# A change to a kernel

A Trainium2 kernel in raw Bass. Each change is traced through the code before it is run; then its result is given, and at the end why.

## The kernel

This version passes the check below. Lines that stand in the diff are not repeated here, as marked.

~~~python
from contextlib import ExitStack
import concourse.bass as bass
from concourse import mybir
F32 = mybir.dt.float32
BF16 = mybir.dt.bfloat16
U32 = mybir.dt.uint32
ALU = mybir.AluOpType
ACT = mybir.ActivationFunctionType
AX_X = mybir.AxisListType.X
PATCH = 16
TOPK = 2
EPS = 1e-5
MASKED = -1.0e10
OTHER_IMAGE = -1.0e30
TABLES = "natural_log_exp_and_others"
WARM = 8
# ... lines 17 to 33 stand in the diff
        def sem(name):
            return ctx.enter_context(nc.semaphore(name))
        def bc(ap, shape):
            return ap.to_broadcast(shape)
        xk = sb("xk", [P, HALVES, CH, HT])
        tokwb_sb = sb("tokwb_sb", [P, CH * D + 1])
        tokw_sb = tokwb_sb[:, 0:CH * D].rearrange("p (c d) -> p c d", c=CH)
        tok_b = tokwb_sb[:, CH * D:CH * D + 1]
        small_sb = sb("small_sb", [D, small.shape[1]])
# ... lines 43 to 51 stand in the diff
        cenb = sb("cenb", [D + 1, D])
        mask = sb("mask", [TT, TT])
        iota_e = sb("iota_e", [TT, E])
        eps_t = sb("eps_t", [TT, 1])
        one_t = sb("one_t", [P, 1])
        zeros = sb("zeros", [P, 512], BF16)
        sel = sb("sel", [P, PAIRS // 2, 2, D])
        gcen = sb("gcen", [D, D])
        a2 = sb("a2", [P, 2, D])
        wv2 = sb("wv2", [P, D])
        betac = sb("betac", [TT, D])
        gate_c = sb("gate_c", [D, E])
        w1c = sb("w1c", [P, PAIRS, F])
        hT = sb("hT", [P, HALVES, HT])
        tT = sb("tT", [P, HALVES, HT])
        nsmax = sb("nsmax", [TT, HALVES, NT])
        e_sb = sb("e_sb", [TT, HALVES, NT, TT])
        ssum = sb("ssum", [TT, HALVES, NT])
        srec = sb("srec", [TT, HALVES, NT])
        vs = sb("vs", [TT, HALVES, NT, D])
        sq = sb("sq", [TT, HALVES, 3, NT, D])
        var = sb("var", [TT, HALVES, 3, NT])
        lnv = sb("lnv", [TT, HALVES, 3, NT])
        rstd = sb("rstd", [TT, HALVES, 3, NT])
        y1d = sb("y1d", [TT, HALVES, NT, 2, D])
        yb = sb("yb", [TT, HALVES, NT, D])
        y1T = sb("y1T", [P, HALVES, HT])
        top = sb("top", [TT, HALVES, NT, 8])
        topi = sb("topi", [TT, HALVES, NT, 8], U32)
        gd = sb("gd", [TT, HALVES, NT])
        gw = sb("gw", [TT, HALVES, NT, TOPK])
        gden = sb("gden", [TT, HALVES, NT])
        hot = sb("hot", [TT, HALVES, NT, TOPK, E])
        g = sb("g", [TT, HALVES, NT, 2, D])
        gT = sb("gT", [P, HALVES, HT])
        xg = sb("xg", [P, HALVES, PAIRS, HT])
        hid = sb("hid", [F, HALVES, E, HT])
        moe = sb("moe", [P, HALVES, HT])
        y3 = sb("y3", [TT, HALVES, NT, D])
        fin = sb("fin", [TT, HALVES, NT, D])
        banks = ctx.enter_context(nc.psum_tensor("banks", [P, 8, 512], F32))
        def tiles(bank, width):
            return banks[0:TT, bank, 0:NT * width].rearrange("p (t d) -> p t d", t=NT)
        p_a, p_wv, p_cgc, p_betac = banks[:, 5, 0:D], banks[:, 6, 0:D], banks[:, 7, 0:D], banks[0:TT, 7, D:2 * D]
        p_h = [banks[:, b, 0:HT] for b in (0, 4)]
        p_t = [banks[:, b, 0:HT] for b in (1, 5)]
# ... lines 98 to 104 stand in the diff
        p_gT = [banks[:, b, 0:HT] for b in (4, 7)]
# ... lines 106 to 112 stand in the diff
        zeros_ready, filled, consts, cenb_ready, g_zero, sel_ready = (
            sem(n) for n in ("zeros_ready", "filled", "consts", "cenb_ready", "g_zero", "sel_ready"))
        gcen_ready, a_psum, wv_psum, cgc_psum = (sem(n) for n in ("gcen_ready", "a_psum", "wv_psum", "cgc_psum"))
        a_ready, wv_ready, cgc_ready = sem("a_ready"), sem("wv_ready"), sem("cgc_ready")
        gate_psum, gate_ready, w1_psum, w1_ready = (
            sem(n) for n in ("gate_psum", "gate_ready", "w1_psum", "w1_ready"))
        h_psum, h_ready, t_psum, t_ready = sem("h_psum"), sem("h_ready"), sem("t_psum"), sem("t_ready")
        s_psum, smax_ready, e_ready, srec_ready = sem("s_psum"), sem("smax_ready"), sem("e_ready"), sem("srec_ready")
        v_psum, vs_ready, y_psum = sem("v_psum"), sem("vs_ready"), sem("y_psum")
        sq_ready = [sem(f"sq_ready{k}") for k in range(3)]
        var_ready = [sem(f"var_ready{k}") for k in range(3)]
        ln_ready = [sem(f"ln_ready{k}") for k in range(3)]
        rstd_ready = [sem(f"rstd_ready{k}") for k in range(3)]
        y1_ready, yb_ready, yT_psum, yT_ready = sem("y1_ready"), sem("yb_ready"), sem("yT_psum"), sem("yT_ready")
        lg_psum, top_ready, topi_ready = sem("lg_psum"), sem("top_ready"), sem("topi_ready")
        gd_ready, ge_ready, gden_ready, gw0_ready, gw_ready = (
            sem(n) for n in ("gd_ready", "ge_ready", "gden_ready", "gw0_ready", "gw_ready"))
# ... lines 130 to 151 stand in the diff
            nc.gpsimd.memset(ident[:, :], 0.0).then_inc(filled, 1)
            nc.gpsimd.memset(mask[:, :], 0.0).then_inc(filled, 1)
            nc.gpsimd.memset(cenb[:, :], -1.0 / D).then_inc(filled, 1)
            nc.gpsimd.memset(eps_t[:, :], EPS).then_inc(consts, 1)
            nc.gpsimd.memset(one_t[:, :], 1.0).then_inc(consts, 1)
            nc.gpsimd.iota(iota_e[:, :], pattern=[[1, E]], base=0, channel_multiplier=0,
                           allow_small_or_imprecise_dtypes=True).then_inc(consts, 1)
            pool.wait_ge(filled, 4)
            nc.gpsimd.affine_select(out=cen2, in_=cen2, compare_op=ALU.not_equal, fill=1.0 - 1.0 / D,
                                    base=0, pattern=[[-1, D]], channel_multiplier=1).then_inc(filled, 1)
            nc.gpsimd.affine_select(out=mask[:, :], in_=mask[:, :], compare_op=ALU.is_gt, fill=MASKED * SCALE,
                                    base=0, pattern=[[-1, TT]], channel_multiplier=1).then_inc(filled, 1)
            nc.gpsimd.affine_select(out=ident[:, :], in_=ident[:, :], compare_op=ALU.not_equal, fill=1.0,
                                    base=0, pattern=[[-1, TT]], channel_multiplier=1).then_inc(consts, 1)
            pool.wait_ge(filled, 6)
            nc.gpsimd.affine_select(out=cen2, in_=cen2, compare_op=ALU.not_equal, fill=1.0 - 1.0 / D,
                                    base=-D, pattern=[[-1, D]], channel_multiplier=1).then_inc(consts, 1)
            nc.gpsimd.affine_select(out=mask[:, 0:N], in_=mask[:, 0:N], compare_op=ALU.is_ge, fill=OTHER_IMAGE,
                                    base=N - 1, pattern=[[0, N]], channel_multiplier=-1).then_inc(consts, 1)
            nc.gpsimd.affine_select(out=mask[:, N:TT], in_=mask[:, N:TT], compare_op=ALU.is_ge, fill=OTHER_IMAGE,
                                    base=-N, pattern=[[0, N]], channel_multiplier=1).then_inc(consts, 1)
            nc.gpsimd.affine_select(out=cenb[:, :], in_=cenb[:, :], compare_op=ALU.not_equal, fill=1.0 - 1.0 / D,
                                    base=0, pattern=[[-1, D]], channel_multiplier=1).then_inc(cenb_ready, 1)
            pool.wait_ge(cenb_ready, 1)
            nc.gpsimd.memset(cenb[D:D + 1, :], 1.0 / D).then_inc(cenb_ready, 1)
            pool.wait_ge(cenb_ready, 2)
            nc.gpsimd.memset(g[:, :, :, :, :], 0.0).then_inc(g_zero, 1)
            nc.gpsimd.memset(sel[:, :, :, :], 0.0).then_inc(sel_ready, 1)
            for r in range(2):
                pool.wait_ge(sel_ready, r + 1)
                nc.gpsimd.affine_select(out=sel[:, :, :, :], in_=sel[:, :, :, :], compare_op=ALU.not_equal, fill=1.0,
                                        base=-(D + 2) * r, pattern=[[-4, PAIRS // 2], [-1, 2], [0, D]],
                                        channel_multiplier=1).then_inc(sel_ready, 1)
        @block.scalar
        def _(act):
            def tokens(h):
                act.wait_ge(h_psum, h + 1)
                nc.scalar.activation(hT[:, h, :], p_h[h], ACT.Identity, bias=tok_b).then_inc(h_ready, 1)
            def exps(h):
                act.wait_ge(smax_ready, h + 1)
# ... lines 192 to 204 stand in the diff
            def w1_copy(k):
                act.wait_ge(w1_psum, k + 1)
                nc.scalar.copy(w1c[:, PG * k:PG * (k + 1), :].rearrange("p a f -> p (a f)"), p_w1[k]).then_inc(w1_ready, 1)
            def gate_exp(h):
                act.wait_ge(gd_ready, h + 1)
                nc.scalar.activation(gw[:, h, :, 1], gd[:, h, :], ACT.Exp).then_inc(ge_ready, 1)
            def gT_copy(h):
                act.wait_ge(gT_psum, h + 1)
                nc.scalar.copy(gT[:, h, :], p_gT[h]).then_inc(gT_ready, 1)
            def relu(h, p):
                act.wait_ge(hid_psum, h * PAIRS + p + 1)
# ... lines 216 to 233 stand in the diff
            nc.scalar.activation(a2[:, :, :], bc(p_a.unsqueeze(1), [P, 2, D]), ACT.Copy, scale=SCALE).then_inc(a_ready, 1)
            act.wait_ge(tokw_in, 16)
            tokens(0)
            exps(0)
# ... lines 238 to 281 stand in the diff
                dve.wait_ge(t_psum, h + 1)
                nc.vector.tensor_copy(tT[:, h, :], p_t[h]).then_inc(t_ready, 1)
# ... lines 284 to 299 stand in the diff
                nc.vector.tensor_tensor(y1d[:, h, :, :, :], bc(p_y[h].unsqueeze(2), shape),
                                        bc(rstd[:, h, 0, :].unsqueeze(2).unsqueeze(3), shape),
                                        ALU.mult).then_inc(y1_ready, 1)
            def y1_beta(h):
# ... lines 304 to 311 stand in the diff
                dve.wait_ge(top_ready, NT * (h + 1))
# ... lines 313 to 318 stand in the diff
                nc.vector.tensor_tensor(hot[:, h, :, :, :], bc(iota_e[:, :].unsqueeze(1).unsqueeze(1), shape),
                                        bc(topi[:, h, :, 0:TOPK].unsqueeze(3), shape),
                                        ALU.is_equal).then_inc(hot_ready, 1)
                dve.wait_ge(gden_ready, h + 1)
                nc.vector.reciprocal(gw[:, h, :, 0], gden[:, h, :]).then_inc(gw0_ready, 1)
                dve.wait_ge(gw0_ready, h + 1)
                nc.vector.tensor_tensor(gw[:, h, :, 1], gw[:, h, :, 1], gw[:, h, :, 0], ALU.mult).then_inc(gw_ready, 1)
                dve.wait_ge(gw_ready, h + 1)
                dve.wait_ge(hot_ready, h + 1)
                nc.vector.tensor_tensor(hot[:, h, :, :, :], hot[:, h, :, :, :],
                                        bc(gw[:, h, :, :].unsqueeze(3), shape), ALU.mult).then_inc(hotw_ready, 1)
                dve.wait_ge(hotw_ready, h + 1)
                dve.wait_ge(g_zero, 1)
                twice = [TT, NT, 2, E]
                nc.vector.tensor_tensor(g[:, h, :, :, 0:E], bc(hot[:, h, :, 0, :].unsqueeze(2), twice),
                                        bc(hot[:, h, :, 1, :].unsqueeze(2), twice), ALU.add).then_inc(g_ready, 1)
# ... lines 335 to 405 stand in the diff
                pe.wait_ge(x_in[h][j], 16)
                for c in range(*X_PARTS[j]):
                    half = slice(D * (c % 2), D * (c % 2 + 1))
                    mm = nc.tensor.matmul(p_h[h][half, :], tokw_sb[:, c, :], xk[:, h, c, :],
                                          start=(c < 2), stop=(c >= CH - 2))
                if j == len(X_PARTS) - 1:
                    mm.then_inc(h_psum, 1)
            def mask_scores(h):
                nc.tensor.matmul(p_s[h], ident[:, :], bc(mask[:, :].unsqueeze(1), [TT, NT, TT]),
                                 start=True, stop=False, skip_group_check=True)
            def project(h):
                pe.wait_ge(h_ready, h + 1)
                nc.tensor.matmul(p_t[h], a2[:, :, :].rearrange("p a d -> p (a d)"), hT[:, h, :],
                                 start=True, stop=True).then_inc(t_psum, 1)
            def scores(h):
                pe.wait_ge(t_ready, h + 1)
                for t in range(NT):
                    cols = slice(TT * t, TT * (t + 1))
                    mm = nc.tensor.matmul(p_s[h][:, t, :], hT[:, h, cols], tT[:, h, cols],
                                          start=False, stop=True, skip_group_check=True)
                mm.then_inc(s_psum, 1)
            def value_rows(h):
                for t in range(NT):
                    mm = nc.tensor.matmul(p_v[h][:, t, :], hT[:, h, TT * t:TT * (t + 1)], wv2[:, :],
                                          start=True, stop=True)
                mm.then_inc(v_psum, 1)
            def residual(h):
                for t in range(NT):
                    nc.tensor.matmul(p_y[h][:, t, :], hT[:, h, TT * t:TT * (t + 1)], cen2,
                                     start=(t == 0), stop=False, skip_group_check=True)
            def attend(h):
                pe.wait_ge(vs_ready, h + 1)
                for t in range(NT):
                    mm = nc.tensor.matmul(p_y[h][:, t, :], e_sb[:, h, t, :], vs[:, h, t, :],
                                          start=False, stop=True, skip_group_check=True)
                mm.then_inc(y_psum, 1)
            def y1_transpose(h):
                pe.wait_ge(y1_ready, h + 1)
                for t in range(NT):
                    mm = nc.tensor.transpose(p_yT[h][:, TT * t:TT * (t + 1)],
                                             y1d[:, h, t, :, :].rearrange("p a d -> p (a d)"), ident[:, :])
                mm.then_inc(yT_psum, 1)
            def w1_centre(k):
                for r in range(2):
                    mm = nc.tensor.matmul(p_w1[k][D * r:D * (r + 1), :], cenb[:, :],
                                          w1x_v[:, r, PG * k:PG * (k + 1), :].rearrange("k p f -> k (p f)"),
                                          start=True, stop=True)
                mm.then_inc(w1_psum, 1)
            def logits(h):
                pe.wait_ge(yT_ready, h + 1)
                for t in range(NT):
                    mm = nc.tensor.matmul(p_lg[h][:, t, :], y1T[0:D, h, TT * t:TT * (t + 1)], gate_c[:, :],
                                          start=True, stop=True)
                mm.then_inc(lg_psum, 1)
            def gates_transpose(h):
                pe.wait_ge(g_ready, h + 1)
                for t in range(NT):
                    mm = nc.tensor.transpose(p_gT[h][:, TT * t:TT * (t + 1)],
                                             g[:, h, t, :, :].rearrange("p r k -> p (r k)"), ident[:, :])
                mm.then_inc(gT_psum, 1)
            def gates_spread(h, j):
                i = h * PAIRS + 2 * j
                pe.wait_ge(gT_ready, h + 1)
                if i:
                    pe.wait_ge(xg_ready, i)
                for r in range(2):
                    rows = slice(D * r, D * (r + 1))
                    nc.tensor.matmul(p_gb[r], sel[rows, j, :, :].rearrange("k a d -> k (a d)"), gT[rows, h, :],
                                     start=True, stop=True).then_inc(gb_psum, 1)
            def gates_spread_first(p):
                pe.wait_ge(g_ready, 1)
                for t in range(NT):
                    for r in range(2):
                        e = 2 * p + r
                        mm = nc.tensor.matmul(p_gb[p][D * r:D * (r + 1), TT * t:TT * (t + 1)],
                                              bc(g[:, 0, t, 0, e:e + 1], [TT, D]), ident[:, :], start=True, stop=True)
                mm.then_inc(gb_psum, 1)
            def experts_in(h, p):
                i = h * PAIRS + p
                pe.wait_ge(xg_ready, i + 1)
                if i >= RING:
                    pe.wait_ge(hid_ready, i - RING + 1)
                for r in range(2):
                    rows = slice(D * r, D * (r + 1))
                    mm = nc.tensor.matmul(p_hid[:, 2 * (p % RING) + r, :], w1c[rows, p, :], xg[rows, h, p, :],
                                          start=True, stop=True)
                mm.then_inc(hid_psum, 1)
            def experts_out(h, p):
                pe.wait_ge(hid_ready, h * PAIRS + p + 1)
                for r in range(2):
                    e = 2 * p + r
                    mm = nc.tensor.matmul(p_moe[h][D * r:D * (r + 1), :], w2_sb[:, e, :], hid[:, h, e, :],
                                          start=(p == 0), stop=(p == PAIRS - 1))
                if p == PAIRS - 1:
# ... lines 500 to 510 stand in the diff
                for _ in range(n):
                    nc.tensor.matmul(banks[:, bank, :], zeros[:, 0:P], zeros[:, :], start=True, stop=True)
            pe.wait_ge(zeros_ready, 1)
            keep_warm(WARM, 4)
            pe.wait_ge(consts, 7)
            pe.wait_ge(small_in, 16)
            for r in range(2):
                mm = nc.tensor.matmul(p_a[D * r:D * (r + 1), :], wq, wk, start=True, stop=True)
            mm.then_inc(a_psum, 1)
            for r in range(2):
                mm = nc.tensor.matmul(p_wv[D * r:D * (r + 1), :], wv, cen2[0:D, :], start=True, stop=True)
# ... lines 522 to 531 stand in the diff
            pe.wait_ge(a_ready, 1)
            project(0)
            pe.wait_ge(wv_ready, 1)
            value_rows(0)
            scores(0)
            residual(0)
# ... lines 538 to 594 stand in the diff
            gates_spread(1, 1)
            experts_out(1, 0)
            experts_in(1, 2)
            experts_in(1, 3)
            gates_spread(1, 2)
            combine(0)
            experts_out(1, 1)
            experts_out(1, 2)
            experts_in(1, 4)
            experts_in(1, 5)
            gates_spread(1, 3)
            experts_bias(1)
            experts_out(1, 3)
            experts_out(1, 4)
            experts_in(1, 6)
            experts_in(1, 7)
            experts_out(1, 5)
# ... lines 612 to 617 stand in the diff
    from concourse.bass_utils import run_bass_kernel_spmd
    a = {k: np.asarray(v) for k, v in inputs.items()}
    x = a["x"]
    B, C, H, W = x.shape
    nh, nw = H // PATCH, W // PATCH
    D, K = a["L0_tok_W"].shape
    E, _, F = a["L0_ffn_w1"].shape
# ... lines 625 to 631 stand in the diff
    tok_b = np.pad(a["L0_tok_b"], (0, 128 - D))
# ... lines 633 to 643 stand in the diff
    args = [nc.dram_tensor(k, v.shape, mybir.dt.from_np(v.dtype), kind="ExternalInput").ap()
            for k, v in arrays.items()]
    out = nc.dram_tensor("out", (B, nh * nw, D), F32, kind="ExternalOutput").ap()
    vit_tower(nc, *args, out)
    r = run_bass_kernel_spmd(nc, [arrays], core_ids=[0])
    return r.results[0]["out"]
~~~

## The check

Each version is built for the chip and then run in the instruction-level simulator with its race detector on. The run must end, and the outputs must be finite and agree with the reference within bounds. A version can fail by a data race, a semaphore race, a deadlock, NaN or inf, wrong values, a read of memory that it has not written, or a refusal by the build. The simulator fills memory that was never written with NaN and refuses most reads of bytes that still belong to an earlier tile.

## Change 1, to the kernel above

~~~diff
--- before.py
+++ after.py
@@ -17,17 +17,17 @@
 def vit_tower(nc: bass.Bass, x_kt, tokw, small, w1x, w2, out):
     P, HALVES, CH, HT = x_kt.shape
     D = small.shape[0]
-    F, E = w2.shape[0], w2.shape[1] // D
+    F, E = w2.shape[0], w2.shape[1] // D - 1
     PAIRS = E // 2
     N = out.shape[1]
     TT = 2 * N
     NT = HT // TT
     SCALE = float(D) ** -0.5
     RING, GB = 2, 2
-    WG = 2
-    PG = PAIRS // WG
+    PG = 2
+    WG = PAIRS // PG
     assert P == 2 * D == F and NT * TT == HT and out.shape[0] * N == HALVES * HT and CH % 2 == 0
-    assert w1x.shape[0] == D + 1 and PG * F == 512
+    assert w1x.shape[0] == D + 1
     with ExitStack() as ctx:
         def sb(name, shape, dt=F32):
             return ctx.enter_context(nc.sbuf_tensor(name, shape, dt))
@@ -43,9 +43,9 @@
         w1x_sb = sb("w1x_sb", [D + 1, E * F + E])
         w1x_v = w1x_sb[:, 0:E * F].rearrange("k (r p f) -> k r p f", r=2, p=PAIRS)
         gatex = w1x_sb[:, E * F:E * F + E]
-        w2_sb = sb("w2_sb", [F, E, D])
-        wq, wk, wv, b2 = (small_sb[:, D * k:D * (k + 1)] for k in range(4))
-        gamma, beta = (small_sb[:, 4 * D + k:4 * D + k + 1] for k in range(2))
+        w2_sb = sb("w2_sb", [F, E + 1, D])
+        wq, wk, wv = (small_sb[:, D * k:D * (k + 1)] for k in range(3))
+        gamma, beta = (small_sb[:, 3 * D + k:3 * D + k + 1] for k in range(2))
         ident = sb("ident", [TT, TT])
         cc2 = sb("cc2", [P, 2, D])
         cen2, cgc2 = cc2[:, 0, :], cc2[:, 1, :]
@@ -98,7 +98,7 @@
         p_s = [tiles(b, TT) for b in (2, 6)]
         p_v = [tiles(b, D) for b in (3, 7)]
         p_gate = banks[0:D, 1, 0:E]
-        p_w1 = [banks[:, b, :] for b in (2, 3)]
+        p_w1 = [banks[:, b, 0:PG * F] for b in (3, 0, 1, 4)]
         p_y = [tiles(b, D) for b in (0, 7)]
         p_yT = [banks[:, b, 0:HT] for b in (1, 7)]
         p_lg = [tiles(b, E) for b in (2, 7)]
@@ -106,7 +106,8 @@
         p_gb = [banks[:, b, 0:HT] for b in (5, 6)]
         p_hid = banks[:, 0:4, 0:HT]
         p_moe = [banks[:, b, 0:HT] for b in (4, 7)]
-        p_cc = [tiles(b, 2 * D) for b in (4, 5)]
+        p_cc = [tiles(b, 2 * D) for b in (4, 5, 6)]
+        ENDS = ((0, 0, NT, p_cc[0]), (1, 0, NT // 2, p_cc[1]), (1, NT // 2, NT, p_cc[2]))
         X_PARTS = tuple((c, c + 2) for c in range(0, CH, 2))
         x_in = [[sem(f"x_in{h}{c}") for c in range(len(X_PARTS))] for h in range(HALVES)]
         tokw_in, small_in, w1_in, w2_in = (sem(n) for n in ("tokw_in", "small_in", "w1_in", "w2_in"))
@@ -130,22 +131,22 @@
         hot_ready, hotw_ready, g_ready, gT_psum, gT_ready = (
             sem(n) for n in ("hot_ready", "hotw_ready", "g_ready", "gT_psum", "gT_ready"))
         gb_psum, xg_ready, hid_psum, hid_ready = sem("gb_psum"), sem("xg_ready"), sem("hid_psum"), sem("hid_ready")
-        moe_psum, moe_ready, cc_psum = sem("moe_psum"), sem("moe_ready"), sem("cc_psum")
+        moe_psum, moe_lo_ready, moe_hi_ready, cc_psum = (
+            sem(n) for n in ("moe_psum", "moe_lo_ready", "moe_hi_ready", "cc_psum"))
         y3_ready, fin_ready, out_done = sem("y3_ready"), sem("fin_ready"), sem("out_done")
         out_v = out.rearrange("b n d -> (b n) d").rearrange("(h t p) d -> h p t d", h=HALVES, t=NT)
         block = ctx.enter_context(nc.Block())
         @block.sync
         def _(sp):
-            sp.dma_start(tokwb_sb[:, :], tokw).then_inc(tokw_in, 16)
             for h in range(HALVES):
                 for j, (c0, c1) in enumerate(X_PARTS):
                     sp.dma_start(xk[:, h, c0:c1, :], x_kt[:, h, c0:c1, :]).then_inc(x_in[h][j], 16)
             sp.dma_start(w1x_sb[:, :], w1x).then_inc(w1_in, 16)
             sp.dma_start(w2_sb[:, :, :].rearrange("f e d -> f (e d)"), w2).then_inc(w2_in, 16)
-            for h in range(HALVES):
-                sp.wait_ge(fin_ready, h + 1)
-                sp.dma_start(out_v[h], fin[:, h, :, :]).then_inc(out_done, 16)
-            sp.wait_ge(out_done, 16 * HALVES)
+            for k, (h, t0, t1, _) in enumerate(ENDS):
+                sp.wait_ge(fin_ready, k + 1)
+                sp.dma_start(out_v[h][:, t0:t1, :], fin[:, h, t0:t1, :]).then_inc(out_done, 16)
+            sp.wait_ge(out_done, 16 * len(ENDS))
         @block.gpsimd
         def _(pool):
             nc.gpsimd.memset(cen2, -1.0 / D).then_inc(filled, 1)
@@ -192,13 +193,32 @@
                 for t in range(NT):
                     nc.scalar.activation(e_sb[:, h, t, :], p_s[h][:, t, :], ACT.Exp, bias=nsmax[:, h, t:t + 1],
                                          accum_out=ssum[:, h, t:t + 1]).then_inc(e_ready, 1)
-            def squares(h, k, src):
-                nc.scalar.activation(sq[:, h, k, :, :], src, ACT.Square, scale=D ** -0.5).then_inc(sq_ready[k], 1)
-            def inverse_deviation(h, k):
-                act.wait_ge(var_ready[k], h + 1)
-                nc.scalar.activation(lnv[:, h, k, :], var[:, h, k, :], ACT.Ln, bias=eps_t[:, :]).then_inc(ln_ready[k], 1)
-                act.wait_ge(ln_ready[k], h + 1)
-                nc.scalar.activation(rstd[:, h, k, :], lnv[:, h, k, :], ACT.Exp, scale=-0.5).then_inc(rstd_ready[k], 1)
+            def squares1(h):
+                act.wait_ge(y_psum, h + 1)
+                nc.scalar.activation(sq[:, h, 0, :, :], p_y[h], ACT.Square, scale=D ** -0.5).then_inc(sq_ready[0], 1)
+            def squares2(k):
+                h, t0, t1, cc = ENDS[k]
+                act.wait_ge(cc_psum, k + 1)
+                nc.scalar.activation(sq[:, h, 1, t0:t1, :], cc[:, t0:t1, 0:D], ACT.Square,
+                                     scale=D ** -0.5).then_inc(sq_ready[1], 1)
+            def squares3(k):
+                h, t0, t1, _ = ENDS[k]
+                act.wait_ge(y3_ready, k + 1)
+                nc.scalar.activation(sq[:, h, 2, t0:t1, :], y3[:, h, t0:t1, :], ACT.Square,
+                                     scale=D ** -0.5).then_inc(sq_ready[2], 1)
+            def inverse_deviation(i, k, h, t0, t1):
+                act.wait_ge(var_ready[i], k + 1)
+                nc.scalar.activation(lnv[:, h, i, t0:t1], var[:, h, i, t0:t1], ACT.Ln,
+                                     bias=eps_t[:, :]).then_inc(ln_ready[i], 1)
+                act.wait_ge(ln_ready[i], k + 1)
+                nc.scalar.activation(rstd[:, h, i, t0:t1], lnv[:, h, i, t0:t1], ACT.Exp,
+                                     scale=-0.5).then_inc(rstd_ready[i], 1)
+            def values(h):
+                act.wait_ge(srec_ready, h + 1)
+                act.wait_ge(v_psum, h + 1)
+                for t in range(NT):
+                    ins = nc.scalar.activation(vs[:, h, t, :], p_v[h][:, t, :], ACT.Copy, scale=srec[:, h, t:t + 1])
+                ins.then_inc(vs_ready, 1)
             def yT_copy(h):
                 act.wait_ge(yT_psum, h + 1)
                 nc.scalar.activation(y1T[:, h, :], p_yT[h], ACT.Identity, bias=one_t[:, :]).then_inc(yT_ready, 1)
@@ -216,18 +236,18 @@
                 slot = 2 * (p % RING)
                 nc.scalar.activation(hid[:, h, 2 * p:2 * p + 2, :], p_hid[:, slot:slot + 2, :],
                                      ACT.Relu).then_inc(hid_ready, 1)
-            def moe_copy(h):
+            def moe_copy(k):
+                h, t0, t1, _ = ENDS[k]
+                cols = slice(TT * t0, TT * t1)
                 act.wait_ge(moe_psum, h + 1)
-                nc.scalar.copy(moe[D:P, h, :], p_moe[h][D:P, :]).then_inc(moe_ready, 1)
-            def squares1(h):
-                act.wait_ge(y_psum, h + 1)
-                squares(h, 0, p_y[h])
-            def squares2(h):
-                act.wait_ge(cc_psum, h + 1)
-                squares(h, 1, p_cc[h][:, :, 0:D])
-            def squares3(h):
-                act.wait_ge(y3_ready, h + 1)
-                squares(h, 2, y3[:, h, :, :])
+                nc.scalar.copy(moe[D:P, h, cols], p_moe[h][D:P, cols]).then_inc(moe_hi_ready, 1)
+            def inverse1(h):
+                inverse_deviation(0, h, h, 0, NT)
+            def inverse2(k):
+                inverse_deviation(1, k, *ENDS[k][0:3])
+            def inverse3(k):
+                inverse_deviation(2, k, *ENDS[k][0:3])
+            act.dma_start(tokwb_sb[:, :], tokw).then_inc(tokw_in, 16)
             act.dma_start(small_sb[:, :], small).then_inc(small_in, 16)
             nc.scalar.preload_act_table_set(TABLES)
             act.wait_ge(a_psum, 1)
@@ -238,44 +258,51 @@
             tokens(1)
             act.wait_ge(consts, 7)
             squares1(0)
-            inverse_deviation(0, 0)
+            inverse1(0)
+            exps(1)
             w1_copy(0)
-            yT_copy(0)
-            exps(1)
             gate_exp(0)
             w1_copy(1)
+            values(1)
+            w1_copy(2)
+            w1_copy(3)
+            squares1(1)
+            inverse1(1)
             gT_copy(0)
             relu(0, 0)
             relu(0, 1)
-            squares1(1)
+            yT_copy(1)
             relu(0, 2)
             relu(0, 3)
-            inverse_deviation(1, 0)
+            gate_exp(1)
             relu(0, 4)
-            yT_copy(1)
             relu(0, 5)
-            gate_exp(1)
+            gT_copy(1)
             relu(0, 6)
             relu(0, 7)
-            gT_copy(1)
             relu(1, 0)
+            relu(1, 1)
             moe_copy(0)
-            relu(1, 1)
             relu(1, 2)
             relu(1, 3)
             squares2(0)
             relu(1, 4)
-            inverse_deviation(0, 1)
+            inverse2(0)
             relu(1, 5)
             relu(1, 6)
             squares3(0)
             relu(1, 7)
-            inverse_deviation(0, 2)
+            inverse3(0)
             moe_copy(1)
+            moe_copy(2)
             squares2(1)
-            inverse_deviation(1, 1)
+            squares2(2)
+            inverse2(1)
+            inverse2(2)
             squares3(1)
-            inverse_deviation(1, 2)
+            squares3(2)
+            inverse3(1)
+            inverse3(2)
         @block.vector
         def _(dve):
             def t_copy(h):
@@ -284,16 +311,24 @@
             def softmax_max(h):
                 dve.wait_ge(s_psum, h + 1)
                 nc.vector.tensor_reduce(nsmax[:, h, :], p_s[h], AX_X, ALU.max, negate=True).then_inc(smax_ready, 1)
-            def values(h):
+            def sums_inverse(h):
                 dve.wait_ge(e_ready, NT * (h + 1))
                 nc.vector.reciprocal(srec[:, h, :], ssum[:, h, :]).then_inc(srec_ready, 1)
+            def values(h):
                 dve.wait_ge(srec_ready, h + 1)
                 dve.wait_ge(v_psum, h + 1)
                 nc.vector.tensor_tensor(vs[:, h, :, :], p_v[h], bc(srec[:, h, :].unsqueeze(2), [TT, NT, D]),
                                         ALU.mult).then_inc(vs_ready, 1)
-            def variance(h, k):
-                dve.wait_ge(sq_ready[k], h + 1)
-                nc.vector.tensor_reduce(var[:, h, k, :], sq[:, h, k, :, :], AX_X, ALU.add).then_inc(var_ready[k], 1)
+            def variance1(h):
+                dve.wait_ge(sq_ready[0], h + 1)
+                nc.vector.tensor_reduce(var[:, h, 0, :], sq[:, h, 0, :, :], AX_X, ALU.add).then_inc(var_ready[0], 1)
+            def variance(i, k):
+                h, t0, t1, _ = ENDS[k]
+                dve.wait_ge(sq_ready[i], k + 1)
+                nc.vector.tensor_reduce(var[:, h, i, t0:t1], sq[:, h, i, t0:t1, :], AX_X, ALU.add).then_inc(var_ready[i], 1)
+            def yT_copy(h):
+                dve.wait_ge(yT_psum, h + 1)
+                nc.vector.tensor_scalar(y1T[:, h, :], p_yT[h], 1.0, None, ALU.add).then_inc(yT_ready, 1)
             def norm1_out(h):
                 dve.wait_ge(rstd_ready[0], h + 1)
                 shape = [TT, NT, 2, D]
@@ -304,8 +339,7 @@
                 dve.wait_ge(y1_ready, h + 1)
                 nc.vector.tensor_tensor(yb[:, h, :, :], y1d[:, h, :, 0, :], bc(betac[:, :].unsqueeze(1), [TT, NT, D]),
                                         ALU.add).then_inc(yb_ready, 1)
-            def gates(h):
-                shape = [TT, NT, TOPK, E]
+            def gates_top(h):
                 dve.wait_ge(lg_psum, h + 1)
                 for t in range(NT):
                     nc.vector.max(top[:, h, t, :], p_lg[h][:, t, :]).then_inc(top_ready, 1)
@@ -313,6 +347,8 @@
                 nc.vector.tensor_tensor(gd[:, h, :], top[:, h, :, 1], top[:, h, :, 0], ALU.subtract).then_inc(gd_ready, 1)
                 for t in range(NT):
                     nc.vector.max_index(topi[:, h, t, :], top[:, h, t, :], p_lg[h][:, t, :]).then_inc(topi_ready, 1)
+            def gates_out(h):
+                shape = [TT, NT, TOPK, E]
                 dve.wait_ge(ge_ready, h + 1)
                 nc.vector.tensor_scalar(gden[:, h, :], gw[:, h, :, 1], 1.0, None, ALU.add).then_inc(gden_ready, 1)
                 dve.wait_ge(topi_ready, NT * (h + 1))
@@ -335,71 +371,86 @@
             def gate_tokens(h, p):
                 dve.wait_ge(gb_psum, h * PAIRS + p + 1)
                 nc.vector.tensor_tensor(xg[:, h, p, :], p_gb[p % GB], y1T[:, h, :], ALU.mult).then_inc(xg_ready, 1)
-            def moe_add(h):
+            def moe_add(k):
+                h, t0, t1, _ = ENDS[k]
+                cols = slice(TT * t0, TT * t1)
                 dve.wait_ge(moe_psum, h + 1)
-                nc.vector.tensor_tensor(moe[0:D, h, :], p_moe[h][0:D, :], y1T[0:D, h, :], ALU.add).then_inc(moe_ready, 1)
-            def norm2_out(h):
-                dve.wait_ge(rstd_ready[1], h + 1)
+                nc.vector.tensor_tensor(moe[0:D, h, cols], p_moe[h][0:D, cols], y1T[0:D, h, cols],
+                                        ALU.add).then_inc(moe_lo_ready, 1)
+            def norm2_out(k):
+                h, t0, t1, cc = ENDS[k]
+                dve.wait_ge(rstd_ready[1], k + 1)
                 dve.wait_ge(yb_ready, h + 1)
-                for t in range(NT):
-                    ins = nc.vector.scalar_tensor_tensor(out=y3[:, h, t, :], in0=p_cc[h][:, t, D:2 * D],
+                for t in range(t0, t1):
+                    ins = nc.vector.scalar_tensor_tensor(out=y3[:, h, t, :], in0=cc[:, t, D:2 * D],
                                                          scalar=rstd[:, h, 1, t:t + 1], in1=yb[:, h, t, :],
                                                          op0=ALU.mult, op1=ALU.add)
                 ins.then_inc(y3_ready, 1)
-            def norm3_out(h):
-                dve.wait_ge(rstd_ready[2], h + 1)
-                nc.vector.tensor_tensor(fin[:, h, :, :], y3[:, h, :, :],
-                                        bc(rstd[:, h, 2, :].unsqueeze(2), [TT, NT, D]), ALU.mult).then_inc(fin_ready, 1)
+            def norm3_out(k):
+                h, t0, t1, _ = ENDS[k]
+                dve.wait_ge(rstd_ready[2], k + 1)
+                nc.vector.tensor_tensor(fin[:, h, t0:t1, :], y3[:, h, t0:t1, :],
+                                        bc(rstd[:, h, 2, t0:t1].unsqueeze(2), [TT, t1 - t0, D]),
+                                        ALU.mult).then_inc(fin_ready, 1)
             nc.vector.memset(zeros[:, :], 0.0).then_inc(zeros_ready, 1)
             dve.wait_ge(small_in, 16)
             dve.wait_ge(consts, 7)
             nc.vector.tensor_scalar(gcen[:, :], cen2[0:D, :], gamma, None, ALU.mult).then_inc(gcen_ready, 1)
             dve.wait_ge(wv_psum, 1)
             nc.vector.tensor_copy(wv2[:, :], p_wv).then_inc(wv_ready, 1)
+            t_copy(0)
+            softmax_max(0)
+            sums_inverse(0)
+            values(0)
             dve.wait_ge(cgc_psum, 1)
             nc.vector.tensor_copy(cgc2, p_cgc).then_inc(cgc_ready, 1)
             nc.vector.tensor_copy(betac[:, :], p_betac).then_inc(cgc_ready, 1)
-            t_copy(0)
-            softmax_max(0)
-            values(0)
-            variance(0, 0)
+            variance1(0)
             t_copy(1)
             dve.wait_ge(gate_psum, 1)
             nc.vector.tensor_copy(gate_c[:, :], p_gate).then_inc(gate_ready, 1)
             norm1_out(0)
             softmax_max(1)
-            gates(0)
+            yT_copy(0)
+            gates_top(0)
+            sums_inverse(1)
+            gates_out(0)
             gate_tokens(0, 0)
+            variance1(1)
             gate_tokens(0, 1)
-            values(1)
+            norm1_out(1)
             gate_tokens(0, 2)
             gate_tokens(0, 3)
-            variance(1, 0)
+            gates_top(1)
             gate_tokens(0, 4)
             gate_tokens(0, 5)
-            norm1_out(1)
+            gates_out(1)
+            dve.wait_ge(cgc_ready, 2)
+            y1_beta(0)
             gate_tokens(0, 6)
             gate_tokens(0, 7)
-            dve.wait_ge(cgc_ready, 2)
-            y1_beta(0)
-            gates(1)
+            y1_beta(1)
             for p in range(4):
                 gate_tokens(1, p)
             moe_add(0)
             gate_tokens(1, 4)
             gate_tokens(1, 5)
-            variance(0, 1)
+            variance(1, 0)
             gate_tokens(1, 6)
             gate_tokens(1, 7)
             norm2_out(0)
-            y1_beta(1)
-            variance(0, 2)
+            variance(2, 0)
             norm3_out(0)
             moe_add(1)
+            moe_add(2)
             variance(1, 1)
+            variance(1, 2)
             norm2_out(1)
-            variance(1, 2)
+            norm2_out(2)
+            variance(2, 1)
+            variance(2, 2)
             norm3_out(1)
+            norm3_out(2)
         @block.tensor
         def _(pe):
             def embed(h, j):
@@ -500,11 +551,13 @@
                     mm.then_inc(moe_psum, 1)
             def experts_bias(h):
                 pe.wait_ge(gT_ready, h + 1)
-                nc.tensor.matmul(p_moe[h][0:D, :], b2, gT[0:D, h, :], start=False, stop=False)
-            def combine(h):
-                pe.wait_ge(moe_ready, 2 * (h + 1))
-                for t in range(NT):
-                    mm = nc.tensor.matmul(p_cc[h][:, t, :], moe[:, h, TT * t:TT * (t + 1)],
+                nc.tensor.matmul(p_moe[h][0:D, :], w2_sb[:, E, :], gT[:, h, :], start=False, stop=False)
+            def combine(k):
+                h, t0, t1, cc = ENDS[k]
+                pe.wait_ge(moe_lo_ready, k + 1)
+                pe.wait_ge(moe_hi_ready, k + 1)
+                for t in range(t0, t1):
+                    mm = nc.tensor.matmul(cc[:, t, :], moe[:, h, TT * t:TT * (t + 1)],
                                           cc2[:, :, :].rearrange("p a d -> p (a d)"), start=True, stop=True)
                 mm.then_inc(cc_psum, 1)
             def keep_warm(n, bank):
@@ -522,10 +575,6 @@
             mm.then_inc(wv_psum, 1)
             pe.wait_ge(tokw_in, 16)
             embed(0, 0)
-            pe.wait_ge(gcen_ready, 1)
-            for r in range(2):
-                nc.tensor.matmul(p_cgc[D * r:D * (r + 1), :], cen2[0:D, :], gcen[:, :], start=True, stop=True)
-            nc.tensor.matmul(p_betac, bc(beta, [D, TT]), cen2[0:D, :], start=True, stop=True).then_inc(cgc_psum, 1)
             embed(0, 1)
             embed(0, 2)
             mask_scores(0)
@@ -538,57 +587,60 @@
             embed(1, 0)
             embed(1, 1)
             embed(1, 2)
-            mask_scores(1)
+            pe.wait_ge(gcen_ready, 1)
+            for r in range(2):
+                nc.tensor.matmul(p_cgc[D * r:D * (r + 1), :], cen2[0:D, :], gcen[:, :], start=True, stop=True)
+            nc.tensor.matmul(p_betac, bc(beta, [D, TT]), cen2[0:D, :], start=True, stop=True).then_inc(cgc_psum, 1)
             attend(0)
             project(1)
             pe.wait_ge(w1_in, 16)
             pe.wait_ge(cenb_ready, 2)
             nc.tensor.matmul(p_gate, cenb[:, :], gatex, start=True, stop=True).then_inc(gate_psum, 1)
+            mask_scores(1)
+            scores(1)
             pe.wait_ge(cgc_ready, 2)
             value_rows(1)
-            scores(1)
-            w1_centre(0)
             pe.wait_ge(gate_ready, 1)
             y1_transpose(0)
-            keep_warm(2, 0)
-            pe.wait_ge(w1_ready, 1)
+            w1_centre(0)
             logits(0)
             w1_centre(1)
-            keep_warm(8, 0)
-            gates_spread_first(0)
-            pe.wait_ge(e_ready, 2 * NT)
-            gates_transpose(0)
-            gates_spread_first(1)
-            pe.wait_ge(w1_ready, 2)
-            experts_in(0, 0)
-            experts_in(0, 1)
+            w1_centre(2)
+            w1_centre(3)
+            keep_warm(3, 5)
             pe.wait_ge(vs_ready, 2)
             residual(1)
             attend(1)
+            gates_spread_first(0)
+            pe.wait_ge(e_ready, 2 * NT)
+            gates_spread_first(1)
+            pe.wait_ge(w1_ready, WG)
+            gates_transpose(0)
+            experts_in(0, 0)
+            experts_in(0, 1)
             pe.wait_ge(sel_ready, 3)
             gates_spread(0, 1)
+            y1_transpose(1)
             pe.wait_ge(w2_in, 16)
-            pe.wait_ge(gT_ready, 1)
             experts_out(0, 0)
             experts_in(0, 2)
             experts_in(0, 3)
+            logits(1)
             gates_spread(0, 2)
             experts_out(0, 1)
             experts_out(0, 2)
             experts_in(0, 4)
             experts_in(0, 5)
-            y1_transpose(1)
             gates_spread(0, 3)
-            experts_bias(0)
             experts_out(0, 3)
             experts_out(0, 4)
-            logits(1)
+            gates_transpose(1)
             experts_in(0, 6)
             experts_in(0, 7)
-            gates_transpose(1)
+            gates_spread(1, 0)
+            experts_bias(0)
             experts_out(0, 5)
             experts_out(0, 6)
-            gates_spread(1, 0)
             experts_out(0, 7)
             experts_in(1, 0)
             experts_in(1, 1)
@@ -612,6 +664,7 @@
             experts_out(1, 6)
             experts_out(1, 7)
             combine(1)
+            combine(2)
 def kernel(**inputs):
     import numpy as np
     import concourse.bacc as bacc
@@ -625,7 +678,7 @@
     tokens = B * nh * nw
     ch = K // 128
     xt = x.reshape(B, C, nh, PATCH, nw, PATCH).transpose(1, 3, 5, 0, 2, 4).reshape(ch, 128, 2, tokens // 2)
-    b2 = np.pad(a["L0_ffn_b2"], ((0, D - E), (0, 0)))
+    b2 = np.pad(a["L0_ffn_b2"], ((0, F - E), (0, 0)))
     w1 = a["L0_ffn_w1"].reshape(E // 2, 2, D, F).transpose(2, 1, 0, 3).reshape(D, E * F)
     b1 = a["L0_ffn_b1"].reshape(E // 2, 2, F).transpose(1, 0, 2).reshape(1, E * F)
     tokw = a["L0_tok_W"].T.reshape(ch, 128, D).transpose(1, 0, 2).reshape(128, ch * D)
@@ -633,11 +686,11 @@
     arrays = {
         "x_kt": xt.transpose(1, 2, 0, 3),
         "tokw": np.concatenate([tokw, tok_b[:, None]], axis=1),
-        "small": np.concatenate([a["L0_attn_Wq"], a["L0_attn_Wk"], a["L0_attn_Wv"], b2,
+        "small": np.concatenate([a["L0_attn_Wq"], a["L0_attn_Wk"], a["L0_attn_Wv"],
                                  a["L0_ffn_gamma"][:, None], a["L0_ffn_beta"][:, None]], axis=1),
         "w1x": np.concatenate([np.concatenate([w1, b1], axis=0),
                                np.concatenate([a["L0_ffn_gate_w"], a["L0_ffn_gate_b"][None]], axis=0)], axis=1),
-        "w2": a["L0_ffn_w2"].transpose(1, 0, 2).reshape(F, E * D),
+        "w2": np.concatenate([a["L0_ffn_w2"].transpose(1, 0, 2).reshape(F, E * D), b2], axis=1),
     }
     arrays = {k: np.ascontiguousarray(v) for k, v in arrays.items()}
     nc = bacc.Bacc("TRN2", target_bir_lowering=False, num_devices=1)
~~~

### Trace

1. Hunks in order.
   - Head: `E` is one less than `w2.shape[1] // D`. `PG = 2`, `WG = PAIRS // PG`, and the 512 assert goes.
   - SBUF: `w2_sb` gains a block, and `small_sb` drops `b2`.
   - PSUM: `p_w1` uses banks 3, 0, 1, 4 with 256 columns. `p_cc` uses 4, 5, 6. `ENDS` has three entries.
   - Semaphores: `moe_ready` is split into `moe_lo_ready` and `moe_hi_ready`.
   - Sync: the `tokwb` load leaves, and there are three output DMAs.
   - Scalar: `values(1)`, `yT_copy(1)`, per-end functions, new order.
   - Vector: `sums_inverse`, `yT_copy(0)`, `gates_top`/`gates_out`, per-end functions, new order.
   - Tensor: `experts_bias` over 128 rows, per-end `combine`, reordered stream, `keep_warm(3, 5)`.
   - Host: `b2` padded to F rows and appended to `w2`.

2. Sizes. The old assert with `WG = 2` gives PG 4 and PAIRS 8, so E = 16, with D = 64 and F = 128. The new `w2` is 16*64 + 64 = 1088 columns, and 1088/64 - 1 = 16. `small` has 3*64 + 2 columns, and gamma is column 192, as concatenated. Each `p_w1` piece is 2*128 = 256 columns. Four pieces cover pairs 0-7, and `w1c[:, PG * k:PG * (k + 1)]` matches.

3. Does the 128-row bias double the bias? `gT` rows 0-63 and 64-127 hold the same gates. The padded `b2` has zero rows 16-127, so only rows 0-15 contribute. `g` past column E is zero by the memset behind `g_zero`. `w2_in` is waited before `experts_out(0, 0)`, which precedes the bias. Values stand.

4. Banks early on PE. `residual(0)` opens bank 0 and `attend(0)` adds later. Between them come `embed(1, *)` in bank 4 and cgc/betac in bank 7, so bank 0's written bits stay. `mask_scores(1)` on bank 6 follows the `wv_ready` wait and is followed at once by `scores(1)`. `value_rows(1)` on bank 7 stands behind `cgc_ready` 2, so both vector copies have read it.

5. First trips of `w1_centre`.
   - k=0 writes bank 3, whose `p_v[0]` reader is closed by `attend(0)`'s `vs_ready` 1.
   - k=1 writes bank 0. `y1_transpose(0)` waited for `y1_ready` 1, which follows norm1, and the scalar square precedes it through rstd.
   - k=2 writes bank 1. `logits(0)` waited for `yT_ready` 1.
   - k=3 writes bank 4. `p_h[1]` was read before `h_ready` 2, which `project(1)` waits for.
   - `keep_warm(3, 5)` overwrites `p_t[1]`, which `t_ready` 2 in `scores(1)` closes.

6. Later reuse. `pe.wait_ge(w1_ready, WG)` with 4 precedes `gates_transpose(0)` (bank 4) and `experts_in(0, 0)` (banks 0, 1) and `(0, 1)` (banks 2, 3). Bank 2's `p_lg[0]` readers finish before `g_ready` 1. `gates_spread_first(1)` on bank 6 waits for `e_ready` 2*NT. The removed `gT_ready` wait before `experts_out(0, 0)` is replaced by the one inside `gates_spread(0, 1)`, so bank 4 is free.

7. Bank 7 chain: `residual(1)` after `vs_ready` 2; `y1_transpose(1)` after `y1_ready` 2; `logits(1)` after `yT_ready` 2; `gates_transpose(1)` after `g_ready` 2; `experts_out(1, 0)` after `gT_ready` 2 in `gates_spread(1, 0)`. Each wait follows the last read of the earlier contents.

8. Two engines now increment `vs_ready` and `yT_ready`. Can the scalar increment meet the wait for 1? Scalar `values(1)` needs `v_psum` 2, which comes from `value_rows(1)`, behind `attend(0)` on PE. Scalar `yT_copy(1)` needs `yT_psum` 2, from `y1_transpose(1)`, behind `logits(0)`. Each second increment is therefore ordered after the first wait, and both waits for 2 need both.

9. Scalar `values(1)`: the last of the NT activations increments. The Trainium skill's PSUM page states that ScalarE's queue is strict FIFO. The operands are `p_v[1]` in PSUM, readable by ScalarE, and `srec[:, h, t:t + 1]`, a `[TT, 1]` scale. It is written by `sums_inverse(1)` before `srec_ready` 2. The output is SBUF.

10. Does vector read a scalar-written `y1T[:, 1]` without a wait? `gate_tokens(1, 0)` needs `gb_psum` 9, from `gates_spread(1, 0)`, behind `logits(1)`, which waited for `yT_ready` 2. That covers `moe_add` too.

11. Deadlock, first half.
    - Scalar `exps(1)` needs `smax_ready` 2. Vector reaches it after norm1_out(0), whose rstd scalar has already produced.
    - `gate_exp(0)` needs `gates_top(0)`, hence `logits(0)`, which stands before `w1_centre(1)`.
    - PE stops at `vs_ready` 2. Scalar gets there through w1_copy(0), gate_exp(0), w1_copy(1), all already fed.
    - `inverse1(1)` needs variance1(1), which comes after `gate_tokens(0, 0)`. That needs only `gates_spread_first(0)`. Then gT_copy(0) runs.

12. Middle. `gates_spread(0, 1)` needs `xg_ready` 2, and vector supplies it before norm1_out(1). `logits(1)` needs scalar yT_copy(1) after relu(0, 1), whose inputs are issued. `gates_top(1)` follows gate_tokens(0, 3), and `experts_in(0, 4)` wants `xg_ready` 5 and `hid_ready` 3, both reachable. `gates_transpose(1)` wants `gates_out(1)`, after gate_tokens(0, 5), whose gb 6 is from `gates_spread(0, 2)`. `gT_copy(1)` then precedes `gates_spread(1, 0)`.

13. Last part. `combine(0)` wants lo 1 and hi 1. `moe_copy(0)` follows relu(1, 1), and `moe_add(0)` follows gate_tokens(1, 3), with gb 12 from spread(1, 1). `experts_in(1, 7)` wants `hid_ready` 14, relu(1, 5), after inverse2(0), which is fed by `variance(1, 0)` before gate_tokens(1, 6). relu(1, 7) sits behind squares3(0), fed by norm2_out(0). No cycle appears.

14. Three ends. `cc_psum`, `y3_ready`, `var_ready`, `rstd_ready` and `fin_ready` count 1, 2, 3 in the same k order on every engine. `combine(1)` writes bank 5 and `combine(2)` bank 6, whose gate readers ended at `xg_ready` 16, waited by `experts_in(1, 7)`. `p_moe[1]` stays in bank 7; scalar reads rows 64-127 and vector rows 0-63, different quadrants. The PSUM page allows different quadrants at once. `moe` columns of ends 1 and 2 are disjoint, and each `combine` waits for both halves. `out_done` ends at 48. The printed lines do not give NT; an NT of 1 would leave end 1 empty, but the per-tile layout suggests 2 or 4.

15. `tokwb` moved to the Activation queue. PE and `tokens` still wait for `tokw_in` 16, so no read precedes it. `y1_beta(0)` keeps its `cgc_ready` 2 wait, and norm2_out(0) waits for `yb_ready` 1.

16. Weighing: no fault was found. The riskiest new accesses are the `p_w1` pieces in banks 0, 1 and 4, closed by `pe.wait_ge(w1_ready, WG)`, and the shared `vs_ready`, closed by `v_psum` 2. The forecast is a pass, with the unseen NT and the builder's view of a Copy with a tensor scale as the remaining risk.

Verdict before the run: it passes the check (chance of passing: 88 in 100).

### Result

The version passed the check.

## Why change 1 passed

A near version failed with a semaphore race:

~~~text
SemaphoreRace: PE (I-709) waits for semaphore $172 moe_ready >= 4, which can be met by DVE (I-385) (incremented it to 3), DVE (I-387) (incremented it to 4) and also by Activation (I-218) (incremented it to 5), Activation (I-220) (incremented it to 6): on hardware the wait may pass after either.
~~~

From that version to this one:

~~~diff
--- before.py
+++ after.py
@@ -132,5 +132,6 @@
             sem(n) for n in ("hot_ready", "hotw_ready", "g_ready", "gT_psum", "gT_ready"))
         gb_psum, xg_ready, hid_psum, hid_ready = sem("gb_psum"), sem("xg_ready"), sem("hid_psum"), sem("hid_ready")
-        moe_psum, moe_ready, cc_psum = sem("moe_psum"), sem("moe_ready"), sem("cc_psum")
+        moe_psum, moe_lo_ready, moe_hi_ready, cc_psum = (
+            sem(n) for n in ("moe_psum", "moe_lo_ready", "moe_hi_ready", "cc_psum"))
         y3_ready, fin_ready, out_done = sem("y3_ready"), sem("fin_ready"), sem("out_done")
         out_v = out.rearrange("b n d -> (b n) d").rearrange("(h t p) d -> h p t d", h=HALVES, t=NT)
@@ -240,5 +241,5 @@
                 cols = slice(TT * t0, TT * t1)
                 act.wait_ge(moe_psum, h + 1)
-                nc.scalar.copy(moe[D:P, h, cols], p_moe[h][D:P, cols]).then_inc(moe_ready, 1)
+                nc.scalar.copy(moe[D:P, h, cols], p_moe[h][D:P, cols]).then_inc(moe_hi_ready, 1)
             def inverse1(h):
                 inverse_deviation(0, h, h, 0, NT)
@@ -376,5 +377,5 @@
                 dve.wait_ge(moe_psum, h + 1)
                 nc.vector.tensor_tensor(moe[0:D, h, cols], p_moe[h][0:D, cols], y1T[0:D, h, cols],
-                                        ALU.add).then_inc(moe_ready, 1)
+                                        ALU.add).then_inc(moe_lo_ready, 1)
             def norm2_out(k):
                 h, t0, t1, cc = ENDS[k]
@@ -554,5 +555,6 @@
             def combine(k):
                 h, t0, t1, cc = ENDS[k]
-                pe.wait_ge(moe_ready, 2 * (k + 1))
+                pe.wait_ge(moe_lo_ready, k + 1)
+                pe.wait_ge(moe_hi_ready, k + 1)
                 for t in range(t0, t1):
                     mm = nc.tensor.matmul(cc[:, t, :], moe[:, h, TT * t:TT * (t + 1)],
~~~

The easiest place to break is the handoff from two engines to `combine(k)`. Scalar `moe_copy(k)` fills `moe[D:P, h, cols]` and vector `moe_add(k)` fills `moe[0:D, h, cols]`.

Ends 1 and 2 both have h = 1, so all four of these instructions wait only for `moe_psum` 2. Nothing keeps one engine's end 2 behind the other engine's end 1.

The near version counted both engines on `moe_ready` and waited for `2 * (k + 1)`. For `combine(1)` that is 4. After end 0 the count is 2. The message shows DVE I-385 and I-387 raising it to 3 and 4, with Activation I-218 and I-220 able to raise it as well. These are likely `moe_add(1)`, `moe_add(2)`, `moe_copy(1)` and `moe_copy(2)`. Two adds alone could pass the wait before the upper rows of end 1 were written. On a chip the matmul could then read rows that `moe_copy(1)` has not yet written (not run).

Here `pe.wait_ge(moe_lo_ready, k + 1)` and `pe.wait_ge(moe_hi_ready, k + 1)` each count one engine. Vector and scalar queues are strict FIFO by the Trainium skill's PSUM page, so each value names one end. The message's complaint is that the count could be met by one engine's increments or by the other's, so that the wait may pass after either.

The earlier kernel's shared `moe_ready` was safe: its second pair needed `moe_psum` 2, which comes after `combine(0)` on PE.

The trace in hindsight. The forecast was right. Step 14 decided the relevant place with "each `combine` waits for both halves". It did not say why one shared count would fail once ends 1 and 2 share `moe_psum` 2, and step 16 ranked the `p_w1` banks and `vs_ready` as riskier, so the main risk is only partly closed. Step 8 did apply the right test, but to `vs_ready` and `yT_ready`: the second engine's increment is ordered after the first wait.

Step 14's "2 or 4" for NT is a guess, as the shapes are not printed. The pass rules out NT = 1, since `combine(1)` would then have an empty loop and no `mm`. The build's view of Copy with a tensor scale, open in step 16, is settled for the build and the simulator only.

To carry over. When a stage fed by two engines is split into pieces that start on the same wait, check whether one engine's increments for two pieces can reach a count meant for one piece from each. A semaphore per producing engine keeps the counts apart where each engine finishes its pieces in order.
